# A change to a kernel

A Trainium2 kernel in raw Bass. Each change is traced through the code before it is run; then its result is given, and at the end why.

## The inputs

From the reference program:

~~~python
kernel_name = 'mk_decoder_preln_d1_seqx_r4_597c94'
~~~

The reference program's inputs, by name, type and shape:

~~~text
x: float32 [16, 256, 256]
ctx_1024: float32 [16, 256, 256]
mask_BxS2_bf0: bool [16, 256]
L0_attn_W_qk: float32 [256, 256]
L0_attn_W_v: float32 [256, 256]
L0_attn_alibi_slope: float32 [1]
L0_xattn_wq: float32 [256, 256]
L0_xattn_wk: float32 [256, 256]
L0_xattn_wv: float32 [256, 256]
L0_xattn_wfc: float32 [256, 256]
L0_ffn_w_gate: float32 [256, 8]
L0_ffn_w_gate_up: float32 [8, 256, 2048]
L0_ffn_w_down: float32 [8, 1024, 256]
~~~

## The kernel

This version passes the check below. Parts that the changes do not touch are left out, as marked.

~~~python
from contextlib import ExitStack
import numpy as np
import concourse.bass as bass
from concourse import mybir
F32 = mybir.dt.float32
F16 = mybir.dt.float16
U32 = mybir.dt.uint32
I32 = mybir.dt.int32
U8 = mybir.dt.uint8
ALU = mybir.AluOpType
ACT = mybir.ActivationFunctionType
AX = mybir.AxisListType
B, S, D = 16, 256, 256
P = 128
NT = S // P
NC = D // P
H, HD = 16, 16
HJ = H // 2
E, F, TOPK = 8, 1024, 2
EPS_LN, EPS_GATE = 1e-5, 1e-9
SCALE = float(D) ** -0.5
HSCALE = float(HD) ** -0.5
# ... lines 23 to 26 left out
SLOT = 128
STREAMS = 4
# ... lines 29 to 38 stand in the diff
DUMMY = E * REGION
ENTRIES = DUMMY + SLOT
FP = 4
ROW, GATE = range(2)
FC = F // P
# ... lines 44 to 46 left out
CHUNK = 1024
CHUNKS = 3
LOCKED = 256
GU_CHUNKS = 2 * F * NC // CHUNK
def decoder_layer(nc, x, ctx_t_in, mask, mask_t_in, w_qk, w_v, slope, wq, wk, wv, wfc, w_gate, w_gu, w_down, out):
    with ExitStack() as stack:
        def sb(name, shape, dt=F32):
            return stack.enter_context(nc.sbuf_tensor(name, shape, dt))
# ... lines 55 to 61 left out
        def sems(name, n=2):
            return [sem(f"{name}{i}") for i in range(n)]
        entries = nc.dram_tensor("entries", [ENTRIES, 2], F32, kind="Internal").ap()
        normed = nc.dram_tensor("normed", [B * S + SLOT, D], F32, kind="Internal").ap()
        gu_split = nc.dram_tensor("gu_split", [E, P, 2, NC * 2 * F], F16, kind="Internal").ap()
        down_split = nc.dram_tensor("down_split", [E, P, 2, FC * D], F16, kind="Internal").ap()
# ... lines 68 to 82 left out
        x_res = sb("x_res", [P, B * NT, D])
# ... lines 84 to 118 left out
        region0 = sb("region0", [P, E])
        count = sb("count", [1, E])
        count_i = sb("count_i", [1, E], I32)
        slots_i = sb("slots_i", [1, E], I32)
        slots_f = sb("slots_f", [1, E])
        slots_left = sb("slots_left", [1, E])
        one_e = sb("one_e", [1, E])
        slot_end = sb("slot_end", [1, E])
        early_past = sb("early_past", [1, E + 1])
# ... lines 128 to 144 stand in the diff
        w_piece = ab("w_piece", [P, 2, CHUNKS, CHUNK])
        w_scaled = ab("w_scaled", [P, CHUNKS, CHUNK])
        w_halves = ab("w_halves", [P, CHUNKS, 2, CHUNK], F16)
        w_raw = w_scaled[:].rearrange("p i c -> p (i c)")[:, 0:6 * NC * D].rearrange("p (i c n) -> p i c n", i=6, c=NC)
        fill_i = ab("fill_i", [P, ENTRIES // P], I32)
# ... lines 150 to 184 left out
        wgu_sb, wd_sb = [], []
# ... lines 186 to 188 left out
        rows = sb("rows", [P, STREAMS, D])
        GAP = 2720
        sb("under_wfc", [P, GAP], U8)
        rows_hi = sb("rows_hi", [P, 2, NC, SLOT], F16)
        rows_lo = sb("rows_lo", [P, 2, NC, SLOT], F16)
        silu_g = sb("silu_g", [P, 2, 2 * SLOT])
        act_t = sb("act_t", [P, 2, 2 * SLOT])
# ... lines 196 to 201 stand in the diff
        front = [bank(f"front{i}") for i in range(2)]
        tail = bank("tail")
        gu_ring = front + t_ring
# ... lines 205 to 210 left out
        down_banks = [s_ring[0], pv]
        rows_bank = s_ring[1]
        consts_loaded, slope_loaded, gate_loaded = map(sem, "consts_loaded slope_loaded gate_loaded".split())
        raw_loaded = sems("raw_loaded", 6)
        pool_const = sem("pool_const")
# ... lines 216 to 221 left out
        x_loaded, ctx_loaded = sems("x_loaded"), sems("ctx_loaded")
# ... lines 223 to 231 left out
        k_stacked, q_stacked = sems("k_stacked"), sems("q_stacked")
        K_STACKS, Q_STACKS = 7, 4
        s_ps, smax, nmt_ps, nmt_sb = map(sem, "s_ps smax nmt_ps nmt_sb".split())
        max_stacked = sems("max_stacked")
# ... lines 236 to 243 left out
        scattered, entry_free, normed_out = sems("scattered"), sem("entry_free"), sems("normed_out")
        piece_in = sems("piece_in")
        piece_hi, piece_split, piece_out = map(sem, "piece_hi piece_split piece_out".split())
# ... lines 247 to 252 stand in the diff
        zeroed, pads_out, stream_out, k_zeroed, ones_set = map(sem, "zeroed pads_out stream_out k_zeroed ones_set".split())
        act_passed, vec_passed, pool_passed = map(sem, "act_passed vec_passed pool_passed".split())
# ... lines 255 to 270 left out
        def _(sp):
# ... lines 272 to 292 left out
            def store_stream(c):
                sp.wait_ge(x2_sb, c + 1)
                sp.dma_start(out[bass.ds(c * S, S)].rearrange("(t p) d -> p t d", p=P),
                             x_res[:, bass.ds(c * NT, NT)]).then_inc(stream_out, 16)
# ... lines 297 to 313 left out
            def store_pieces(b, k, p):
                sp.wait_ge(piece_split, CHUNKS * b + CHUNKS)
                for i in range(CHUNKS):
                    q = p * CHUNKS + i
                    if q < GU_CHUNKS:
                        to = gu_split[bass.ds(k, 1), :, :, q * CHUNK:(q + 1) * CHUNK]
                    else:
                        to = down_split[bass.ds(k, 1), :, :, (q - GU_CHUNKS) * CHUNK:(q - GU_CHUNKS + 1) * CHUNK]
                    sp.dma_start(to.rearrange("e p a n -> p (e a) n"), w_halves[:, i]).then_inc(piece_out, 16)
# ... lines 323 to 349 left out
            def q_rows(half, at, p):
                sp.dma_start(q_stack[at:at + Q_ROWS, p], half[:].rearrange("p c q -> p (c q)")).then_inc(q_stacked[p], 16)
# ... lines 352 to 415 left out
            attention_loop(sp, first_fronts, iteration)
            def entries_at(s, j):
# ... lines 418 to 427 stand in the diff
            for j in range(STREAMS):
                entries_at(j, j)
            sp.wait_ge(piece_out, 16 * CHUNKS * B)
            first = expert(0)
            load_gate_up(first, 0)
# ... lines 433 to 454 left out
            def slot(s, j, weights, ahead):
                if weights:
                    e, new = expert(s + STREAMS), other(s + STREAMS)
                    sp.wait_ge(gu_ps, FP * s + FP)
                    load_gate_up(e, j, new)
                    sp.wait_ge(down_ps, s + 1)
# ... lines 461 to 477 stand in the diff
            def rsqrt_norm1(n):
                pool.wait_ge(ln1_var, n + 1)
# ... lines 480 to 492 left out
            nc.gpsimd.memset(ident[:], 0.0).then_inc(pool_const, 1)
            nc.gpsimd.memset(tri[:], 1.0).then_inc(pool_const, 1)
            nc.gpsimd.memset(half_neg[:], -0.5).then_inc(pool_const, 1)
            nc.gpsimd.iota(iota_e[:], pattern=[[1, E]], base=0, channel_multiplier=0,
                           allow_small_or_imprecise_dtypes=True).then_inc(pool_const, 1)
            nc.gpsimd.iota(region0[:], pattern=[[REGION, E]], base=0, channel_multiplier=0,
                           allow_small_or_imprecise_dtypes=True).then_inc(pool_const, 1)
            nc.gpsimd.iota(ids[:], pattern=[[S, B], [P, NT], [0, TOPK]], base=0, channel_multiplier=1,
# ... lines 501 to 519 stand in the diff
                                    pattern=[[1, P]], channel_multiplier=-1).then_inc(pool_const, 1)
            def alibi_select():
                pool.wait_ge(alibi_set, 1)
                nc.gpsimd.affine_select(out=alibi[:, 0:P], in_=alibi[:, 0:P], compare_op=ALU.is_ge, fill=NEG, base=0,
                                        pattern=[[-1, P]], channel_multiplier=1).then_inc(alibi_masked, 1)
                nc.gpsimd.affine_select(out=alibi[:, P:P + S], in_=alibi[:, P:P + S], compare_op=ALU.is_ge, fill=NEG,
                                        base=P, pattern=[[-1, S]], channel_multiplier=1).then_inc(alibi_masked, 1)
# ... lines 527 to 529 left out
            def scatter_part(p, i):
                nc.gpsimd.indirect_dma_start(
                    out=entries, out_offset=bass.IndirectOffsetOnAxis(ap=pos_i[:, p, i:i + 1], axis=0),
                    in_=entry[:, p, i], in_offset=None).then_inc(scattered[p], 16)
# ... lines 534 to 544 left out
            def rest(src, halves, ready, lo, n):
                pool.wait_ge(ready, n + 1)
                nc.gpsimd.tensor_tensor(halves[:, LO], src[:], halves[:, HI], ALU.subtract).then_inc(lo, 1)
# ... lines 548 to 592 left out
            def fill_entries():
                pool.wait_ge(fill_step, 3)
                nc.gpsimd.dma_start(entries.rearrange("(p j) w -> p j w", p=P), fill[:]).then_inc(scattered[1], FILL)
# ... lines 596 to 627 left out
            def gather(s, j):
                known = EARLY_TOKENS * S if isinstance(s, int) and s < EARLY else B * S + SLOT
                pool.wait_ge(row_sb, s + 1)
                if not isinstance(s, int) or s >= STREAMS:
                    pool.wait_ge(rt_ps, s - STREAMS + 1)
                pool.sem_inc(pool_passed, 1)
# ... lines 634 to 639 stand in the diff
                    pool.wait_ge(y_out, 16 * s)
                pool.sem_inc(pool_passed, 1)
                nc.gpsimd.indirect_dma_start(
                    out=out, out_offset=bass.IndirectOffsetOnAxis(ap=place_i[:, j:j + 1], axis=0),
                    in_=y_sb[:, j], in_offset=None, compute_op=ALU.add).then_inc(y_out, 16)
# ... lines 645 to 654 left out
            def behind_gates(s, f):
                pool.wait_ge(gu_ps, FP * s + f + 1)
# ... lines 657 to 670 left out
            def results(s):
                scatter_results(s, s % STREAMS, s // STREAMS)
            for s in range(2 * STREAMS):
# ... lines 674 to 683 left out
                if s == 3:
                    pool.wait_ge(stream_out, 16 * B)
# ... lines 686 to 698 left out
                if s == 7:
# ... lines 700 to 702 left out
                    results(5)
                gather(s + STREAMS, s % STREAMS)
            results(6)
            results(7)
            for p in range(2):
                pool.wait_ge(normed_out[p], 16 * (B // 2 + 1))
            with pool.Fori(2, GROUPS - 1) as g:
# ... lines 710 to 718 stand in the diff
                return nc.scalar.activation(to, frm, ACT.Copy)
            def as_chunks(bank_):
                return bank_[:].rearrange("p (c n) -> p c n", c=NC)
            act.wait_ge(ones_set, 1)
            for p in range(2):
                nc.scalar.activation(k_stack[:, p].rearrange("p r j q -> p (r j q)").bitcast(F32),
                                     ones[:, 0:1].to_broadcast([P, HJ * S]), ACT.Copy, scale=0.0).then_inc(k_zeroed, 1)
# ... lines 726 to 776 left out
            def h_exp(b, g, r):
# ... lines 778 to 783 left out
                nc.scalar.activation(probs_t[:, g % 2, r], t_ring[r][:].rearrange("p (j q) -> p j q", j=2),
                                     ACT.Exp, bias=mask_bias[:, g % 2, bass.ds(b, 1)]).then_inc(exp_sb, 1)
# ... lines 786 to 928 left out
            def act_round(s, f):
                act.wait_ge(act_sb, FP * s + f + 1)
                if not isinstance(s, int) or s > 0:
                    if f < FP - 1:
                        act.wait_ge(act_used, (FP - 1) * (s - 1) + f + 1)
                    else:
                        act.wait_ge(down_ps, s)
                copy(act_hi[:, f], act_t[:, f % 2]).then_inc(ahi_sb, 1)
            def result(s, j):
                act.wait_ge(down_ps, s + 1)
                act.wait_ge(place_sb, s + 1)
                if not isinstance(s, int) or s >= STREAMS:
                    act.wait_ge(y_out, 16 * (s - STREAMS + 1))
                nc.scalar.activation(y_sb[:, j], down_banks[j % 2][:, 0:D], ACT.Copy, scale=slot_gate[:, j:j + 1]
                                     ).then_inc(y0_sb, 1)
# ... lines 944 to 950 left out
            def slot(s, j, ahead):
                first = isinstance(s, int) and s == 0
                for f in range(FP):
                    act.wait_ge(gu_ps, FP * s + f + 1)
                    if not first or f >= 2:
                        act.wait_ge(act_sb, FP * s + f - 1)
                    nc.scalar.activation(silu_g[:, f % 2], gu_ring[f][:, 0:2 * SLOT], ACT.Silu,
                                         scale=1 / (WSCALE * RSCALE)).then_inc(silu_sb, 1)
                    if f >= 1:
                        act_round(s, f - 1)
                    if f == 1 and ahead:
                        rows_round(s + 1, 1 - j % 2)
                    if f == 2 and j % 2 == 1:
                        result(s - 1, j - 1)
                    if isinstance(s, int):
                        last_tail(s, f)
                act_round(s, FP - 1)
# ... lines 968 to 987 left out
            for s in range(2 * STREAMS):
                slot(s, s % STREAMS, True)
# ... lines 990 to 998 stand in the diff
                vec.sem_inc(vec_passed, 1)
                for t in range(NT):
# ... lines 1001 to 1008 left out
            def variance(k, mo, ve, step, var):
                vec.wait_ge(step, LN_STEPS * k + 2)
                nc.vector.tensor_scalar(ve, mo[:, :, 1], EPS_LN, None, ALU.add).then_inc(var, 1)
# ... lines 1012 to 1059 left out
            def f_q(n):
                vec.wait_ge(qhi_sb, n + 1)
                nc.vector.scalar_tensor_tensor(q_lo[:], bank_b(n)[:].rearrange("p (c n) -> p c n", c=NC),
                                               HSCALE * UNSCALE, q_hi[:], ALU.mult, ALU.subtract).then_inc(qlo_sb, 1)
            def f_k(n):
                vec.wait_ge(khi_sb, n + 1)
                nc.vector.scalar_tensor_tensor(k_lo[:], bank_b(n)[:].rearrange("p (c n) -> p c n", c=NC), UNSCALE,
                                               k_hi[:], ALU.mult, ALU.subtract).then_inc(klo_sb, 1)
            def h_max(s, n0, n1):
                for n in range(n0, n1):
                    vec.wait_ge(s_ps, 16 * s + n + 1)
                    nc.vector.tensor_reduce(nmax[:, n // HJ, :, n % HJ],
                                            s_ring[n % 2][:].rearrange("p (r k) -> p r k", r=2),
                                            AX.X, ALU.max, negate=True).then_inc(smax, 1)
# ... lines 1074 to 1091 left out
            def t_add(c):
                vec.wait_ge(fc_ps, c + 1)
                nc.vector.scalar_tensor_tensor(residual(c), tail[:].rearrange("p (t d) -> p t d", t=NT), UNSCALE,
                                               residual(c), ALU.mult, ALU.add).then_inc(x2_sb, 1)
# ... lines 1096 to 1112 left out
            def t_gate_max(c):
                vec.wait_ge(gate_ps, c + 1)
                nc.vector.tensor_reduce(lmax[:], gate_logits(), AX.X, ALU.max).then_inc(gate_step, 1)
            def t_shift(c):
                vec.wait_ge(gate_step, GATE_STEPS * c + 1)
                nc.vector.tensor_tensor(logits[:], gate_logits(), lmax[:].unsqueeze(2).to_broadcast([P, NT, E]),
                                        ALU.subtract).then_inc(logits_sb, 1)
# ... lines 1120 to 1122 left out
            def t_sum(c):
                vec.wait_ge(gexp_sb, c + 1)
                nc.vector.tensor_reduce(gsum[:], gexp[:], AX.X, ALU.add).then_inc(gate_step, 1)
# ... lines 1126 to 1142 left out
            def t_den(c):
                vec.wait_ge(gate_step, GATE_STEPS * c + 6)
                nc.vector.tensor_tensor(gden[:], top_v[:, :, 0], top_v[:, :, 1], ALU.add).then_inc(gate_step, 1)
            def t_index_f(c):
                vec.wait_ge(gate_step, GATE_STEPS * c + 8)
                nc.vector.tensor_copy(top_f[:], top_i[:, :, 0:TOPK]).then_inc(gate_step, 1)
# ... lines 1149 to 1161 left out
            def t_chosen(c):
                vec.wait_ge(gate_step, GATE_STEPS * c + 13)
                nc.vector.tensor_tensor(chosen[:], onehot[:, :, 0], onehot[:, :, 1], ALU.add).then_inc(chosen_sb, 1)
# ... lines 1165 to 1303 left out
            nc.vector.memset(row_const[:, 2], 0.0)
            nc.vector.memset(ones[:], 1.0).then_inc(ones_set, 1)
# ... lines 1306 to 1311 stand in the diff
            f_aggr1(0)
            f_var1(0)
# ... lines 1314 to 1319 left out
            def weight_rest(i):
                vec.wait_ge(w_hi, i + 1)
                nc.vector.scalar_tensor_tensor(w_split[:, i, LO], w_raw[:, i], PSCALE, w_split[:, i, HI],
                                               ALU.mult, ALU.subtract).then_inc(w_lo, 1)
            def query_zero():
                nc.vector.memset(q_stack[:], 0.0).then_inc(q_zeroed, 1)
            def masks():
                vec.wait_ge(consts_loaded, 16 * CONST_LOADS)
                nc.vector.tensor_scalar(mask_h[:], mask_u8[:], MASK_K, None, ALU.mult).then_inc(mask_rows_set, 1)
# ... lines 1329 to 1338 stand in the diff
                vec.wait_ge(fill_step, 2)
                nc.vector.tensor_scalar(fill[:, :, ROW], fill_i[:], float(B * S), None, ALU.add
# ... lines 1341 to 1387 left out
            def then(ins):
                step[0] += 1
                ins.then_inc(slot_step, 1)
                vec.wait_ge(slot_step, step[0])
# ... lines 1392 to 1394 left out
            def slots_of(added):
                if added:
                    then(nc.vector.tensor_scalar(count[:], count[:], float(added), None, ALU.add))
                then(nc.vector.tensor_copy(count_i[:], count[:]))
                then(nc.vector.tensor_scalar(slots_i[:], count_i[:], SLOT.bit_length() - 1, None,
                                             ALU.arith_shift_right))
                then(nc.vector.tensor_copy(slots_f[:], slots_i[:]))
# ... lines 1402 to 1409 left out
            def experts(n0, n):
                at = slice(n0, n0 + n)
# ... lines 1412 to 1414 left out
            def slot_firsts(n0, n):
                at = slice(n0, n0 + n)
# ... lines 1417 to 1419 left out
            def early_table(part):
# ... lines 1421 to 1431 left out
                if part == 2:
                    experts(0, EARLY)
                    slot_firsts(0, EARLY)
                    then(nc.vector.tensor_copy(slot_tab[:, 0, 0:EARLY], slot_r1[:, 0:EARLY]))
                    nc.vector.memset(slot_tab[:, 2, 0:STREAMS], 1)
                    nc.vector.tensor_tensor(slot_tab[:, 2, STREAMS:EARLY], slot_ec[:, STREAMS:EARLY],
                                            slot_ec[:, 0:EARLY - STREAMS], ALU.not_equal).then_inc(table_sb, 1)
# ... lines 1439 to 1445 stand in the diff
                    then(nc.vector.tensor_tensor(jump_use[:], early_used[:, 1:E + 1], slots_f[:], ALU.subtract))
                if part == 2:
                    jumps(LATE)
                    experts(EARLY, LATE)
# ... lines 1450 to 1462 stand in the diff
                                               RSCALE, rows_hi[:, p], ALU.mult, ALU.subtract).then_inc(rlo_sb, 1)
            def act_rest(s, f):
# ... lines 1465 to 1471 stand in the diff
                if not isinstance(s, int) or s >= STREAMS:
# ... lines 1473 to 1478 stand in the diff
                vec.wait_ge(place_sb, s + 1)
                if not isinstance(s, int) or s >= STREAMS:
                    vec.wait_ge(y_out, 16 * (s - STREAMS + 1))
                nc.vector.tensor_scalar(y_sb[:, j], down_banks[j % 2][:, 0:D], slot_gate[:, j:j + 1], None, ALU.mult
                                        ).then_inc(y1_sb, 1)
            def last_tail(s, f):
# ... lines 1485 to 1497 left out
                    t_place(B - 1, 1)
                if s == 5 and f > 1:
# ... lines 1500 to 1505 stand in the diff
                    vec.wait_ge(silu_sb, FP * s + f + 1)
                    if not first or f >= 2:
                        vec.wait_ge(alo_sb, FP * s + f - 1)
                    nc.vector.scalar_tensor_tensor(act_t[:, f % 2], gu_ring[f][:, 2 * SLOT:4 * SLOT],
                                                   ASCALE / (WSCALE * RSCALE), silu_g[:, f % 2], ALU.mult, ALU.mult
                                                   ).then_inc(act_sb, 1)
                    if f >= 1:
# ... lines 1513 to 1520 stand in the diff
                    if f == 3:
                        slot_places(s, j)
                        if more:
                            slot_rows(s + STREAMS, j, g + 1)
                act_rest(s, FP - 1)
# ... lines 1526 to 1549 left out
                t_choose(b - 1, 0)
            last_maxima()
# ... lines 1552 to 1562 stand in the diff
                return nc.tensor.transpose(to, frm, ident[0:frm.shape[0], 0:frm.shape[0]])
            def transpose_tiles(bank_, src):
                for t in range(NT):
                    for c in range(NC):
# ... lines 1567 to 1575 left out
            def project(bank_, src, w, t, products, start=False, stop=False):
                for i, (a, r) in enumerate(products):
                    for c in range(NC):
                        o = nc.tensor.matmul(bank_[:, t * D:(t + 1) * D], src[:, r, c, t * P:(t + 1) * P],
                                             w_split[:, w, a, c], start=(start and i == 0 and c == 0),
# ... lines 1581 to 1587 stand in the diff
            def f_xnt(n):
                pe.wait_ge(ln1_done, n + 1)
# ... lines 1590 to 1958 left out
            def gate_up(s, j, f):
                if not isinstance(s, int) or s > 0:
                    pe.wait_ge(act_sb, FP * (s - 1) + f + 1)
                elif f == 0:
                    pe.wait_ge(on_sb, 2 * B - 2)
                elif f == 1:
                    pe.wait_ge(qlo_sb, B)
# ... lines 1966 to 1973 stand in the diff
                                             r[:, j % 2, c], start=(i == 0), stop=(i == len(products) - 1))
                o.then_inc(gu_ps, 1)
            def down(s, j, g, f):
                pe.wait_ge(alo_sb, FP * s + f + 1)
                if f == 0:
# ... lines 1979 to 1981 left out
                    elif isinstance(s, int) and s == 1:
                        pe.wait_ge(on_sb, 2 * B)
# ... lines 1984 to 1989 stand in the diff
                        o = nc.tensor.matmul(down_banks[j % 2][:, 0:D], a[:, f, k * SLOT:(k + 1) * SLOT],
                                             wd_sb[j][:, w, tile_ * D:(tile_ + 1) * D], start=(tile_ == 0 and i == 0),
                                             stop=(tile_ == FC - 1 and i == len(products) - 1))
                o.then_inc(down_ps if f == FP - 1 else act_used, 1)
# ... lines 1994 to 2009 left out
            def slot(s, j, g, ahead):
                if not isinstance(s, int) or s > 0:
                    pe.wait_ge(rlo_sb, s + 1)
                    pe.wait_ge(wgu_in[j], 16 * g + 16)
                for f in range(FP):
                    if not isinstance(s, int) or s > 0 or f > 1:
                        gate_up(s, j, f)
                    if isinstance(s, int):
                        last_tail(s, f)
                    if ahead and f == 1:
                        rows_transposed(s + 1, (j + 1) % STREAMS, g + (j + 1) // STREAMS)
                    if f >= 2:
                        down(s, j, g, f - 2)
                    elif not isinstance(s, int) or s > 0:
                        down(s - 1, (j - 1) % STREAMS, g - (0 if j else 1), FP - 2 + f)
# ... lines 2025 to 2055 left out
            for s in range(2 * STREAMS):
                slot(s, s % STREAMS, s // STREAMS, True)
# ... lines 2058 to 2064 stand in the diff
def kernel(x, ctx_1024, mask_BxS2_bf0, L0_attn_W_qk, L0_attn_W_v, L0_attn_alibi_slope, L0_xattn_wq, L0_xattn_wk,
           L0_xattn_wv, L0_xattn_wfc, L0_ffn_w_gate, L0_ffn_w_gate_up, L0_ffn_w_down):
    import concourse.bacc as bacc
    from concourse.bass_utils import run_bass_kernel_spmd
    def by_head(w):
        return w.T.reshape(D, 2, HJ // 2, 2, HD).transpose(0, 3, 1, 4, 2).reshape(D, D)
# ... lines 2071 to 2082 left out
~~~

## The check

Each version is built for the chip and then run in the instruction-level simulator with its race detector on. The run must end, and the outputs must be finite and agree with the reference within bounds. A version can fail by a data race, a semaphore race, a deadlock, NaN or inf, wrong values, a read of memory that it has not written, or a refusal by the build. The simulator fills memory that was never written with NaN and refuses most reads of bytes that still belong to an earlier tile.

## Change 1, to the kernel above

~~~diff
--- before.py
+++ after.py
@@ -29,10 +29,13 @@
 EARLY = 16
 EARLY_TOKENS = 13
 EARLY_STRIDE = 13
-NSLOT = B * S * TOPK // SLOT + E - 1
-GROUPS = (NSLOT + STREAMS - 1) // STREAMS
-TABLE = GROUPS * STREAMS
-LATE = TABLE - EARLY
+HALF = SLOT // 2
+MIXED = E * HALF // SLOT
+FULL = B * S * TOPK // SLOT
+NSLOT = FULL + MIXED
+GROUPS = NSLOT // STREAMS
+LATE = NSLOT - EARLY
+assert MIXED == STREAMS and NSLOT == GROUPS * STREAMS
 assert EARLY == 4 * STREAMS
 assert EARLY_STRIDE * (STREAMS - 1) + EARLY // STREAMS <= (EARLY_TOKENS * S * TOPK - E * (SLOT - 1)) // SLOT
 REGION = B * S + SLOT
@@ -128,17 +131,43 @@
         early_used = sb("early_used", [1, E + 1])
         jump = sb("jump", [1, E])
         jump_use = sb("jump_use", [1, E])
-        slot_id = sb("slot_id", [1, TABLE])
-        slot_order = sb("slot_order", [1, TABLE])
+        slot_id = sb("slot_id", [1, NSLOT])
+        slot_order = sb("slot_order", [1, NSLOT])
         past = sb("past", [1, LATE, E])
         past_jump = sb("past_jump", [1, LATE, E])
-        slot_e = sb("slot_e", [1, TABLE])
-        slot_ec = sb("slot_ec", [1, TABLE])
-        slot_r = sb("slot_r", [1, TABLE])
-        slot_r1 = sb("slot_r1", [1, TABLE])
-        slot_r2 = sb("slot_r2", [1, TABLE])
-        slot_tab = sb("slot_tab", [1, 3, TABLE], I32)
-        slot_entry = sb("slot_entry", [P, TABLE, 2])
+        slot_e = sb("slot_e", [1, NSLOT])
+        slot_ec = sb("slot_ec", [1, NSLOT])
+        slot_r = sb("slot_r", [1, NSLOT])
+        slot_r1 = sb("slot_r1", [1, NSLOT])
+        slot_r2 = sb("slot_r2", [1, NSLOT])
+        slot_tab = sb("slot_tab", [1, 3, NSLOT], I32)
+        units_i = sb("units_i", [1, E], I32)
+        odd_i = sb("odd_i", [1, E], I32)
+        odd_f = sb("odd_f", [1, E])
+        odd_end = sb("odd_end", [1, E])
+        odd_row = sb("odd_row", [1, E + 1])
+        odd_jump = sb("odd_jump", [1, E])
+        pairs_over = sb("pairs_over", [1, 1])
+        half_id = sb("half_id", [1, 2 * MIXED])
+        half_add = sb("half_add", [1, MIXED, 2])
+        half_q = sb("half_q", [1, 2 * MIXED])
+        half_past = sb("half_past", [1, 2 * MIXED, E])
+        half_jump = sb("half_jump", [1, 2 * MIXED, E])
+        half_r = sb("half_r", [1, 2 * MIXED])
+        half_r1 = sb("half_r1", [1, 2 * MIXED])
+        half_e = sb("half_e", [1, 2 * MIXED])
+        half_ec = sb("half_ec", [1, 2 * MIXED])
+        is_pair = sb("is_pair", [1, MIXED])
+        pair_r = sb("pair_r", [1, MIXED, 2])
+        pair_r1 = sb("pair_r1", [1, MIXED, 2])
+        pair_e = sb("pair_e", [1, MIXED, 2])
+        pair_r2 = sb("pair_r2", [1, MIXED, 2])
+        pair_e1 = sb("pair_e1", [1, MIXED, 2])
+        half_last = sb("half_last", [1, MIXED, 2])
+        half_tab = sb("half_tab", [1, 3, MIXED, 2], I32)
+        entry_b = sb("entry_b", [HALF, MIXED, 2])
+        place_b = sb("place_b", [HALF, STREAMS], U32)
+        slot_entry = sb("slot_entry", [P, NSLOT, 2])
         row_i = sb("row_i", [P, STREAMS], U32)
         place_i = sb("place_i", [P, STREAMS], U32)
         slot_gate = sb("slot_gate", [P, STREAMS])
@@ -196,6 +225,15 @@
         act_hi = sb("act_hi", [P, FP, 2 * SLOT], F16)
         act_lo = sb("act_lo", [P, FP, 2 * SLOT], F16)
         y_sb = sb("y_sb", [P, STREAMS, D])
+        second = x_res[:].rearrange("p t d -> p (t d)").bitcast(F16)
+        wgu_b = [second[:, 0:2 * NC * 2 * F].rearrange("p (a n) -> p a n", a=2)]
+        wd_b = [second[:, 2 * NC * 2 * F:2 * (NC * 2 * F + FC * D)].rearrange("p (a n) -> p a n", a=2)]
+        for i in range(1, 3):
+            wgu_b.append(sb(f"wgu_b{i}", [P, 2, NC * 2 * F], F16)[:])
+        wd_b.append(sb("wd_b1", [P, 2, FC * D], F16)[:])
+        wd_b.append(second[:, 2 * (NC * 2 * F + FC * D):].rearrange("p (a n) -> p a n", a=2))
+        def second_of(m):
+            return m % 3
         s_ring = [bank(f"s_ring{i}") for i in range(2)]
         t_ring = [bank(f"t_ring{i}") for i in range(2)]
         pv = bank("pv")
@@ -247,6 +285,7 @@
         slot_step, table_sb, fill_step = map(sem, "slot_step table_sb fill_step".split())
         entry_in, row_sb, place_sb, y_out = sems("entry_in", STREAMS), sem("row_sb"), sem("place_sb"), sem("y_out")
         rows_in, wgu_in, wd_in = sems("rows_in", STREAMS), sems("wgu_in", STREAMS), sems("wd_in", STREAMS)
+        wgu_b_in, wd_b_in = sems("wgu_b_in", 3), sems("wd_b_in", 3)
         rt_ps, rhi_sb, rlo_sb, gu_ps, silu_sb, act_sb = map(
             sem, "rt_ps rhi_sb rlo_sb gu_ps silu_sb act_sb".split())
         ahi_sb, alo_sb, down_ps, y0_sb, y1_sb, act_used = map(sem, "ahi_sb alo_sb down_ps y0_sb y1_sb act_used".split())
@@ -418,10 +457,31 @@
                 row = sp.value_load(slot_tab[0:1, 0, bass.ds(s, 1)], min_val=0, max_val=DUMMY)
                 sp.dma_start(slot_entry[:, bass.ds(s, 1)], entries[bass.ds(row, SLOT)].rearrange("(t p) w -> p t w", p=P)
                              ).then_inc(entry_in[j], 16)
+            def half_entries_at(s, j):
+                for h in range(2):
+                    row = sp.value_load(half_tab[0:1, 0, s - FULL, h:h + 1], min_val=0, max_val=DUMMY)
+                    sp.dma_start(slot_entry[HALF * h:HALF * h + HALF, s:s + 1],
+                                 entries[bass.ds(row, HALF)].rearrange("(t p) w -> p t w", p=HALF)
+                                 ).then_inc(entry_in[j], 16)
+                sp.dma_start(entry_b[:, s - FULL:s - FULL + 1],
+                             entries[bass.ds(row, HALF)].rearrange("(t p) w -> p t w", p=HALF)
+                             ).then_inc(entry_in[j], 16)
             def expert(s):
+                if isinstance(s, int) and s >= FULL:
+                    return sp.value_load(half_tab[0:1, 1, s - FULL, 0:1], min_val=0, max_val=E - 1)
                 return sp.value_load(slot_tab[0:1, 1, bass.ds(s, 1)], min_val=0, max_val=E - 1)
             def other(s):
+                if isinstance(s, int) and s >= FULL:
+                    return sp.value_load(half_tab[0:1, 2, s - FULL, 0:1], min_val=0, max_val=1)
                 return sp.value_load(slot_tab[0:1, 2, bass.ds(s, 1)], min_val=0, max_val=1)
+            def load_second(m):
+                e, i = sp.value_load(half_tab[0:1, 1, m, 1:2], min_val=0, max_val=E - 1), second_of(m)
+                if m >= 3:
+                    sp.wait_ge(gu_ps, FP * (FULL + m - 3) + FP)
+                sp.dma_start(wgu_b[i], gu_split[bass.ds(e, 1)].rearrange("e p a n -> p (e a) n")).then_inc(wgu_b_in[i], 16)
+                if m >= 3:
+                    sp.wait_ge(down_ps, FULL + m - 3 + 1)
+                sp.dma_start(wd_b[i], down_split[bass.ds(e, 1)].rearrange("e p a n -> p (e a) n")).then_inc(wd_b_in[i], 16)
             sp.wait_ge(table_sb, 1)
             sp.wait_ge(scattered[1], 64 * (EARLY_TOKENS // 2) + 16)
             sp.wait_ge(scattered[0], 64 * (EARLY_TOKENS - EARLY_TOKENS // 2))
@@ -461,17 +521,31 @@
                     load_down(e, j, new)
                 if ahead:
                     sp.wait_ge(row_sb, s + STREAMS + 1)
-                    entries_at(s + 2 * STREAMS, j)
+                    if isinstance(s, int) and s + 2 * STREAMS >= FULL:
+                        half_entries_at(s + 2 * STREAMS, j)
+                    else:
+                        entries_at(s + 2 * STREAMS, j)
             for s in range(2 * STREAMS):
                 slot(s, s % STREAMS, True, True)
             sp.wait_ge(table_sb, 2)
             for p in range(2):
                 sp.wait_ge(scattered[p], 64 * (B // 2) + (16 if p == 1 else 0))
-            with sp.Fori(2, GROUPS - 2) as g:
-                for j in range(STREAMS):
-                    slot(STREAMS * g + j, j, True, True)
-            for s in range(TABLE - 2 * STREAMS, NSLOT - STREAMS):
-                slot(s, s % STREAMS, True, False)
+            def slots(g0, g1):
+                with sp.Fori(g0, g1) as g:
+                    for j in range(STREAMS):
+                        slot(STREAMS * g + j, j, True, True)
+            slots(2, 5)
+            sp.wait_ge(table_sb, 3)
+            sp.wait_ge(stream_out, 16 * B)
+            load_second(0)
+            slots(5, 8)
+            load_second(1)
+            slots(8, 11)
+            load_second(2)
+            slots(11, GROUPS - 3)
+            for s in range(FULL - 2 * STREAMS, FULL):
+                slot(s, s % STREAMS, True, s + STREAMS < FULL)
+            load_second(3)
         @block.gpsimd
         def _(pool):
             pool.sem_inc(entry_free, 1)
@@ -501,19 +575,25 @@
                            allow_small_or_imprecise_dtypes=True).then_inc(pool_const, 1)
             nc.gpsimd.iota(fill_i[:], pattern=[[1, ENTRIES // P]], base=0, channel_multiplier=ENTRIES // P
                            ).then_inc(pool_const, 1)
-            early, late = EARLY // STREAMS, LATE // STREAMS
+            early, late = EARLY // STREAMS, (FULL - EARLY) // STREAMS
             for to, stride in ((slot_id, EARLY_STRIDE), (slot_order, early)):
                 nc.gpsimd.iota(to[:, 0:EARLY].rearrange("a (i j) -> a i j", j=STREAMS),
                                pattern=[[1, early], [stride, STREAMS]], base=0, channel_multiplier=0,
                                allow_small_or_imprecise_dtypes=True).then_inc(pool_const, 1)
-                nc.gpsimd.iota(to[:, EARLY:TABLE].rearrange("a (i j) -> a i j", j=STREAMS),
+                nc.gpsimd.iota(to[:, EARLY:FULL].rearrange("a (i j) -> a i j", j=STREAMS),
                                pattern=[[1, late], [late, STREAMS]], base=0, channel_multiplier=0,
                                allow_small_or_imprecise_dtypes=True).then_inc(pool_const, 1)
+                nc.gpsimd.iota(to[:, FULL:NSLOT], pattern=[[1, MIXED]], base=FULL - EARLY, channel_multiplier=0,
+                               allow_small_or_imprecise_dtypes=True).then_inc(pool_const, 1)
+            nc.gpsimd.iota(half_id[:], pattern=[[1, 2 * MIXED]], base=0, channel_multiplier=0,
+                           allow_small_or_imprecise_dtypes=True).then_inc(pool_const, 1)
+            nc.gpsimd.iota(half_add[:], pattern=[[0, MIXED], [HALF, 2]], base=0, channel_multiplier=0,
+                           allow_small_or_imprecise_dtypes=True).then_inc(pool_const, 1)
             nc.gpsimd.iota(alibi[:, 0:P], pattern=[[1, P]], base=0, channel_multiplier=-1,
                            allow_small_or_imprecise_dtypes=True).then_inc(pool_const, 1)
             nc.gpsimd.iota(alibi[:, P:P + S], pattern=[[1, S]], base=-P, channel_multiplier=-1,
                            allow_small_or_imprecise_dtypes=True).then_inc(pool_const, 1)
-            pool.wait_ge(pool_const, 13)
+            pool.wait_ge(pool_const, 17)
             nc.gpsimd.affine_select(out=ident[:], in_=ident[:], compare_op=ALU.not_equal, fill=1.0, base=0,
                                     pattern=[[-1, P]], channel_multiplier=1).then_inc(pool_const, 1)
             nc.gpsimd.affine_select(out=tri[:], in_=tri[:], compare_op=ALU.is_gt, fill=0.0, base=0,
@@ -634,6 +714,14 @@
                 nc.gpsimd.indirect_dma_start(
                     out=rows[:, j], out_offset=None, in_=normed[0:known],
                     in_offset=bass.IndirectOffsetOnAxis(ap=row_i[:, j:j + 1], axis=0)).then_inc(rows_in[j], 16)
+            def scatter_halves(s, j, g):
+                pool.wait_ge((y0_sb, y1_sb)[j % 2], 2 * g + j // 2 + 1)
+                for h, places in enumerate((place_i, place_b)):
+                    half = slice(HALF * h, HALF * h + HALF)
+                    pool.wait_ge(y_out, 16 * (2 * s - FULL + h))
+                    nc.gpsimd.indirect_dma_start(
+                        out=out, out_offset=bass.IndirectOffsetOnAxis(ap=places[0:HALF, j:j + 1], axis=0),
+                        in_=y_sb[half, j], in_offset=None, compute_op=ALU.add).then_inc(y_out, 16)
             def scatter_results(s, j, g):
                 pool.wait_ge((y0_sb, y1_sb)[j % 2], 2 * g + j // 2 + 1)
                 if not isinstance(s, int) or s > 0:
@@ -710,9 +798,9 @@
                 for j in range(STREAMS):
                     gather(STREAMS * g + STREAMS + j, j)
                     scatter_results(STREAMS * g + j, j, g)
-            for s in range(TABLE - STREAMS, NSLOT):
-                results(s)
-            pool.wait_ge(y_out, 16 * NSLOT)
+            for s in range(FULL, NSLOT):
+                scatter_halves(s, s % STREAMS, s // STREAMS)
+            pool.wait_ge(y_out, 16 * (NSLOT + MIXED))
         @block.scalar
         def _(act):
             def copy(to, frm):
@@ -990,9 +1078,8 @@
             with act.Fori(2, GROUPS - 1) as g:
                 for j in range(STREAMS):
                     slot(STREAMS * g + j, j, True)
-            for s in range(TABLE - STREAMS, NSLOT):
+            for s in range(FULL, NSLOT):
                 slot(s, s % STREAMS, s + 1 < NSLOT)
-            result(NSLOT - 1, (NSLOT - 1) % STREAMS)
         @block.vector
         def _(vec):
             def stats_of(src, st, step):
@@ -1306,6 +1393,7 @@
             nc.vector.memset(one_e[:], 1.0)
             nc.vector.memset(early_past[:], float(EARLY))
             nc.vector.memset(early_used[:], 0.0)
+            nc.vector.memset(odd_row[:], float(DUMMY))
             nc.vector.memset(xn3[:, 1, 0], 0.0).then_inc(zeroed, 1)
             nc.vector.memset(v_aug[:, 0], 0.0).then_inc(slot_step, 1)
             f_stats1(0, 0, 0)
@@ -1329,10 +1417,10 @@
                 nc.vector.tensor_scalar(mask_bias[:], mask_t8[:], MASK_BIAS, None, ALU.mult).then_inc(mask_set, 1)
             def alibi_scale():
                 vec.wait_ge(slope_loaded, 16)
-                vec.wait_ge(pool_const, 15)
+                vec.wait_ge(pool_const, 19)
                 nc.vector.tensor_scalar(alibi[:], alibi[:], slope_sb[:, 0:1], None, ALU.mult).then_inc(alibi_set, 1)
             def fill_rows():
-                vec.wait_ge(pool_const, 15)
+                vec.wait_ge(pool_const, 19)
                 nc.vector.tensor_copy(next_row[:], region0[:])
                 nc.vector.memset(fill[:], 0.0).then_inc(fill_step, 1)
                 nc.vector.tensor_scalar(fill_i[:], fill_i[:], SLOT - 1, None, ALU.bitwise_and).then_inc(fill_step, 1)
@@ -1439,7 +1527,7 @@
             def late_table(part):
                 if part == 0:
                     count_rows(B)
-                    slots_of(SLOT - 1)
+                    slots_of(HALF - 1)
                 if part == 1:
                     then(nc.vector.tensor_tensor(slots_left[:], slots_f[:], early_used[:, 0:E], ALU.subtract))
                     ends_of(slots_left, EARLY, LATE)
@@ -1450,13 +1538,54 @@
                 if part == 3:
                     slot_firsts(EARLY, LATE)
                     then(nc.vector.scalar_tensor_tensor(
-                        slot_r2[:, EARLY:TABLE], early_used[:, 0:1].to_broadcast([1, LATE]), float(SLOT),
-                        slot_r1[:, EARLY:TABLE], ALU.mult, ALU.add))
-                    then(nc.vector.tensor_scalar(slot_tab[:, 0, EARLY:TABLE], slot_r2[:, EARLY:TABLE], float(DUMMY), None,
+                        slot_r2[:, EARLY:NSLOT], early_used[:, 0:1].to_broadcast([1, LATE]), float(SLOT),
+                        slot_r1[:, EARLY:NSLOT], ALU.mult, ALU.add))
+                    then(nc.vector.tensor_scalar(slot_tab[:, 0, EARLY:NSLOT], slot_r2[:, EARLY:NSLOT], float(DUMMY), None,
                                                  ALU.min))
-                    nc.vector.tensor_tensor(slot_tab[:, 2, EARLY:TABLE], slot_ec[:, EARLY:TABLE],
-                                            slot_ec[:, EARLY - STREAMS:TABLE - STREAMS], ALU.not_equal
+                    nc.vector.tensor_tensor(slot_tab[:, 2, EARLY:NSLOT], slot_ec[:, EARLY:NSLOT],
+                                            slot_ec[:, EARLY - STREAMS:NSLOT - STREAMS], ALU.not_equal
                                             ).then_inc(table_sb, 1)
+            def half_table(part):
+                if part == 0:
+                    then(nc.vector.tensor_scalar(units_i[:], count_i[:], HALF.bit_length() - 1, None,
+                                                 ALU.arith_shift_right))
+                    then(nc.vector.tensor_scalar(odd_i[:], units_i[:], 1, None, ALU.bitwise_and))
+                    then(nc.vector.tensor_copy(odd_f[:], odd_i[:]))
+                    then(nc.vector.tensor_tensor_scan(odd_end[:], one_e[:], odd_f[:], 0.0, ALU.mult, ALU.add))
+                    then(nc.vector.tensor_scalar(pairs_over[:], slot_end[:, E - 1:E], float(EARLY - FULL), 0.0,
+                                                 ALU.add, ALU.max))
+                if part == 1:
+                    then(nc.vector.scalar_tensor_tensor(half_q[:], pairs_over[:].to_broadcast([1, 2 * MIXED]), -2.0,
+                                                        half_id[:], ALU.mult, ALU.add))
+                    then(nc.vector.tensor_tensor(half_past[:], odd_end[:].unsqueeze(1).to_broadcast([1, 2 * MIXED, E]),
+                                                 half_q[:].unsqueeze(2).to_broadcast([1, 2 * MIXED, E]), ALU.is_le))
+                    then(nc.vector.scalar_tensor_tensor(odd_row[:, 0:E], slots_f[:], float(SLOT), region0[0:1],
+                                                        ALU.mult, ALU.add))
+                    then(nc.vector.tensor_tensor(odd_jump[:], odd_row[:, 1:E + 1], odd_row[:, 0:E], ALU.subtract))
+                    then(nc.vector.tensor_tensor(half_jump[:], half_past[:],
+                                                 odd_jump[:].unsqueeze(1).to_broadcast([1, 2 * MIXED, E]), ALU.mult))
+                if part == 2:
+                    then(nc.vector.tensor_reduce(half_r[:], half_jump[:], AX.X, ALU.add))
+                    then(nc.vector.tensor_scalar(half_r1[:], half_r[:], odd_row[:, 0:1], None, ALU.add))
+                    then(nc.vector.tensor_reduce(half_e[:], half_past[:], AX.X, ALU.add))
+                    then(nc.vector.tensor_scalar(half_ec[:], half_e[:], float(E - 1), None, ALU.min))
+                    then(nc.vector.tensor_scalar(is_pair[:], slot_e[:, FULL:NSLOT], float(E - 1), None, ALU.is_le))
+                    then(nc.vector.tensor_tensor(pair_r[:], slot_r2[:, FULL:NSLOT].unsqueeze(2).to_broadcast([1, MIXED, 2]),
+                                                 half_add[:], ALU.add))
+                if part == 3:
+                    odd_r = half_r1[:].rearrange("a (m h) -> a m h", h=2)
+                    odd_e = half_ec[:].rearrange("a (m h) -> a m h", h=2)
+                    taken = is_pair[:].unsqueeze(2).to_broadcast([1, MIXED, 2])
+                    then(nc.vector.tensor_tensor(pair_r1[:], pair_r[:], odd_r, ALU.subtract))
+                    then(nc.vector.tensor_tensor(pair_e[:], slot_ec[:, FULL:NSLOT].unsqueeze(2).to_broadcast([1, MIXED, 2]),
+                                                 odd_e, ALU.subtract))
+                    then(nc.vector.tensor_tensor(pair_r2[:], pair_r1[:], taken, ALU.mult))
+                    then(nc.vector.tensor_tensor(pair_e1[:], pair_e[:], taken, ALU.mult))
+                    then(nc.vector.tensor_tensor(half_tab[:, 0], pair_r2[:], odd_r, ALU.add))
+                    then(nc.vector.tensor_tensor(half_last[:], pair_e1[:], odd_e, ALU.add))
+                    then(nc.vector.tensor_copy(half_tab[:, 1], half_last[:]))
+                    nc.vector.tensor_tensor(half_tab[:, 2, :, 0], half_last[:, :, 0], slot_ec[:, FULL - STREAMS:FULL],
+                                            ALU.not_equal).then_inc(table_sb, 1)
             def rows_rest(s, p):
                 vec.wait_ge(rhi_sb, s + 1)
                 nc.vector.scalar_tensor_tensor(rows_lo[:, p], rows_bank[:, 0:D].rearrange("p (c n) -> p c n", c=NC),
@@ -1465,7 +1594,7 @@
                 vec.wait_ge(ahi_sb, FP * s + f + 1)
                 nc.vector.tensor_tensor(act_lo[:, f], act_t[:, f % 2], act_hi[:, f], ALU.subtract).then_inc(alo_sb, 1)
             def slot_rows(s, j, g):
-                vec.wait_ge(entry_in[j], 16 * g + 16)
+                vec.wait_ge(entry_in[j], 16 * g + (48 if isinstance(s, int) and s >= FULL else 16))
                 vec.sem_inc(vec_passed, 1)
                 nc.vector.tensor_copy(row_i[:, j:j + 1], slot_entry[:, bass.ds(s, 1), ROW]).then_inc(row_sb, 1)
             def slot_places(s, j):
@@ -1473,6 +1602,8 @@
                     vec.wait_ge(y_out, 16 * (s - STREAMS + 1))
                 vec.sem_inc(vec_passed, 1)
                 nc.vector.tensor_copy(place_i[:, j:j + 1], slot_entry[:, bass.ds(s, 1), ROW])
+                if isinstance(s, int) and s >= FULL:
+                    nc.vector.tensor_copy(place_b[:, j:j + 1], entry_b[:, s - FULL:s - FULL + 1, ROW])
                 nc.vector.tensor_copy(slot_gate[:, j:j + 1], slot_entry[:, bass.ds(s, 1), GATE]).then_inc(place_sb, 1)
             def result(s, j):
                 vec.wait_ge(down_ps, s + 1)
@@ -1500,6 +1631,8 @@
                     late_table(f - 2)
                 if s == 6 and f < 2:
                     late_table(f + 2)
+                if s == 7:
+                    half_table(f)
             def slot(s, j, g, more, ahead):
                 first = isinstance(s, int) and s == 0
                 for f in range(FP):
@@ -1513,8 +1646,7 @@
                         act_rest(s, f - 1)
                     if f == 1 and ahead:
                         rows_rest(s + 1, 1 - j % 2)
-                    last = isinstance(s, int) and s == NSLOT - 1
-                    if f == (1 if last else 2) and j % 2 == 0 and not first:
+                    if f == 2 and j % 2 == 0 and not first:
                         result(s - 1, (j - 1) % STREAMS)
                     if isinstance(s, int):
                         last_tail(s, f)
@@ -1552,11 +1684,12 @@
             last_attention()
             for s in range(2 * STREAMS):
                 slot(s, s % STREAMS, s // STREAMS, True, True)
-            with vec.Fori(2, GROUPS - 1) as g:
+            with vec.Fori(2, GROUPS - 2) as g:
                 for j in range(STREAMS):
                     slot(STREAMS * g + j, j, g, True, True)
-            for s in range(TABLE - STREAMS, NSLOT):
-                slot(s, s % STREAMS, s // STREAMS, False, s + 1 < NSLOT)
+            for s in range(FULL - STREAMS, NSLOT):
+                slot(s, s % STREAMS, s // STREAMS, s < FULL, s + 1 < NSLOT)
+            result(NSLOT - 1, (NSLOT - 1) % STREAMS)
         @block.tensor
         def _(pe):
             def transpose(to, frm):
@@ -1581,7 +1714,7 @@
                                              stop=(stop and i == len(products) - 1 and c == NC - 1))
                 return o
             OF_HI, OF_LO = ((HI, HI), (LO, HI)), ((HI, LO),)
-            pe.wait_ge(pool_const, 15)
+            pe.wait_ge(pool_const, 19)
             def weights(n, w):
                 if isinstance(n, int) and n == 0:
                     pe.wait_ge(w_lo, w + 1)
@@ -1966,8 +2099,20 @@
                 else:
                     pe.wait_ge(exp_sb, 16 * B - 3 + f)
                 products = [(c, w, r) for c in range(NC) for w, r in ((HI, rows_hi), (HI, rows_lo), (LO, rows_hi))]
+                mixed = isinstance(s, int) and s >= FULL
+                if mixed and f == 0:
+                    pe.wait_ge(wgu_b_in[second_of(s - FULL)], 16 * ((s - FULL) // 3) + 16)
                 for part in range(4):
                     half, tile_ = part // 2, 2 * f + part % 2
+                    if mixed:
+                        for h, w_ in enumerate((wgu_sb[j], wgu_b[second_of(s - FULL)])):
+                            to = part * SLOT + h * HALF
+                            for i, (c, w, r) in enumerate(products):
+                                at = c * 2 * F + half * F + tile_ * P
+                                o = nc.tensor.matmul(gu_ring[f][:, to:to + HALF], w_[:, w, at:at + P],
+                                                     r[:, j % 2, c, h * HALF:h * HALF + HALF], start=(i == 0),
+                                                     stop=(i == len(products) - 1))
+                        continue
                     for i, (c, w, r) in enumerate(products):
                         at = c * 2 * F + half * F + tile_ * P
                         o = nc.tensor.matmul(gu_ring[f][:, part * SLOT:(part + 1) * SLOT], wgu_sb[j][:, w, at:at + P],
@@ -1984,6 +2129,20 @@
                     else:
                         pe.wait_ge((y0_sb, y1_sb)[j % 2], 2 * g + j // 2)
                 products = ((act_hi, HI), (act_lo, HI), (act_hi, LO))
+                mixed = isinstance(s, int) and s >= FULL
+                if mixed and f == 0:
+                    pe.wait_ge(wd_b_in[second_of(s - FULL)], 16 * ((s - FULL) // 3) + 16)
+                if mixed:
+                    for k in range(2):
+                        for i, (a, w) in enumerate(products):
+                            tile_ = 2 * f + k
+                            for h, w_ in enumerate((wd_sb[j], wd_b[second_of(s - FULL)])):
+                                at = k * SLOT + h * HALF
+                                o = nc.tensor.matmul(down_banks[j % 2][HALF * h:HALF * h + HALF, 0:D], a[:, f, at:at + HALF],
+                                                     w_[:, w, tile_ * D:(tile_ + 1) * D], start=(tile_ == 0 and i == 0),
+                                                     stop=(tile_ == FC - 1 and i == len(products) - 1))
+                    o.then_inc(down_ps if f == FP - 1 else act_used, 1)
+                    return
                 for k in range(2):
                     for i, (a, w) in enumerate(products):
                         tile_ = 2 * f + k
@@ -2058,7 +2217,7 @@
             with pe.Fori(2, GROUPS - 1) as g:
                 for j in range(STREAMS):
                     slot(STREAMS * g + j, j, g, True)
-            for s in range(TABLE - STREAMS, NSLOT):
+            for s in range(FULL, NSLOT):
                 slot(s, s % STREAMS, s // STREAMS, s + 1 < NSLOT)
             for f in range(FP - 2, FP):
                 down(NSLOT - 1, (NSLOT - 1) % STREAMS, GROUPS - 1, f)
~~~

### Trace

1. Hunks in order.
 - Constants: FULL=8192/128=64, MIXED=4, NSLOT=68, GROUPS=17, LATE=52; TABLE goes.
 - Tables shrink to 68; `odd_*`, `half_*`, `pair_*`, `half_tab`, `entry_b`, `place_b` are new.
 - `wgu_b`/`wd_b`: three second weight sets, partly over `x_res`. Six semaphores `wgu_b_in`, `wd_b_in`.
 - SP: `half_entries_at`, `expert`/`other` for s>=64, `load_second`, split loops.
 - Pool: four more iotas, `pool_const` thresholds 17 and 19, `scatter_halves`, new final count.
 - Act: the tail runs 64..67 and the trailing `result` goes.
 - Vector: `odd_row` memset, `slots_of(HALF - 1)`, `half_table`, a 48 wait, the `place_b` copy, no `last` case, a trailing `result`.
 - PE: 64-wide halves in `gate_up` and `down`, a shorter tail.

2. Table capacity. Units per expert are ceil(count/64). The total is at most 128+7=135. With p pairs and o odd halves, 2p+o<=135, so p+ceil(o/2)<=68. Since o<=8, p is at least 60, and all odd halves fit in 8 half places. Extremes: p=64, o=7 gives seven halves in four mixed slots; p=67, o=1 gives `pairs_over`=3 and q=6-6=0 at m=3, h=0. No token is lost.

3. `slots_f` is (count+63)>>7, which is units>>1; `units_i` reads the same raised `count_i` >>6, and `odd_i` is its low bit. The odd half starts at `region0 + slots_f*128`, the next unit after the pairs. `odd_row[8]` keeps DUMMY from the memset, so q past all odds lands on DUMMY, and DUMMY+64 stays inside ENTRIES. `pairs_over` = `slot_end[E-1]` + 16 - 64 needs `slot_end` to be the running sum of `slots_left`; `ends_of` is left out. The late ids start at 0 (iota `base=0`), which agrees with that reading, and ids 48..51 sit at 64..67.

4. Select step. `is_pair` is `slot_e <= 7`; `(pair_r1*taken)+odd_r` gives pair or odd row, exact below 2^24. `pair_r` adds 0 or 64. Do steps read unfinished results? Each goes through `then`, which waits on `slot_step`; the last op reads `half_last` after a `then`. `half_tab[:, 2, :, 1]` is never written, but `other` reads only index 0.

5. `pool_const`: old 13 plus two (FULL ranges, one per loop turn) plus `half_id` and `half_add` is 17; two selects make 19. Each printed wait agrees. Vector reads `half_id` after its wait for 19.

6. SP trips. Static s=0..7; loops cover g=2..13, s=8..55, whose `entries_at(s+8)` ends at 63. Static 56..59 call `half_entries_at` for 64..67; 56..63 load weights for 60..67. `half_tab` is read only after `table_sb` 3, which Vector posts at s=7, f=3. Vector reaches that from slots whose entries and weights came from earlier SP code, so SP can wait there.

7. `entry_in[j]`: 16 groups give 256, three DMAs add 48, so 304. Vector at s=60..63 passes g+1=16: 16*16+48=304. Could the new increments meet the wait for 256? SP issues them after `row_sb` s+5, so row 60 (for s=56) was already read. Closed.

8. `wgu_b[0]` lies over `x_res`: 32*256*4=32768 bytes = 16384 fp16; 8192 + 4096 + 4096 fills it exactly. Could the load overwrite live residuals? SP waits `stream_out` 16*B, so the stores have read it, and `table_sb` 3, whose counts follow from every chunk's gate and hence from its norm. Some of those readers are left out, but their results feed the counts.

9. `load_second(3)` reuses set 0: it waits `gu_ps` 4*64+4=260 and `down_ps` 65, when slot 64 has finished. It follows slot 63's loads, so PE has the stream weights for 64..67. PE waits 16, 16, 16, 32 for m=0..3. Slot 64's last down is issued in PE slot 65, ahead of slot 67's wait. No cycle.

10. PE gate-up. Each 64-column group runs all six products before the next start. The Trainium skill's PSUM page says a start clears the written bits of the whole bank, not the data; earlier groups are complete, so nothing is lost. In `down` the two halves are open at once in one bank. Does h=1's start damage h=0? That page gives the zero region as bank × written quadrants: partitions 0-63 and 64-127 are disjoint. Output start 64 with M=64 is a legal column tile. `o` is set before each increment.

11. Tail. Act does results 64 (s=65) and 66 (s=67). Vector does 63 (s=64), 65 (s=66), and 67 afterwards. PE finishes `down(67)` at g=16. Vector's loop ends at g=14 (s=59), then 60..67; `slot_rows` reaches 67. PE and Act loop g=2..15, then 64..67. Pool gathers up to 67 and scatters 8..63 in its loop.

12. `scatter_halves`: waits are 16*(2s-64+h): s=64 gives 64 and 65, s=67 gives 70 and 71; the end is 72*16. Could a token under both experts collide in a slot? The halves are separate DMAs with a full wait between, which the Trainium skill's DMA page asks for with accumulates. Fill rows are `&127` of consecutive entries, so unique within a half. Vector's y waits for s<=67 reach only 16*64, all posted by single scatters.

13. `place_b` is copied before `slot_gate`'s `place_sb` increment, as `place_i` is; `result` waits `place_sb`, and Pool waits that result's semaphore. `entry_b` landed with the 48. Its offsets start at partition 0, and y's source at 64. The absent `pool_passed` increment has no printed waiter.

14. Space: the added weights take 16+16+8 KiB, and small tables net about 0.8 KiB (1288 added, 448 removed). The total cannot be formed, since the arena and weight allocations are left out. Six more semaphores likewise. Shapes of the loads agree: [128,2,4096] and [128,2,2048].

15. Weighing: no printed line gives a fault. The riskiest new access is the weight load over `x_res`, closed by `sp.wait_ge(stream_out, 16 * B)` with `sp.wait_ge(table_sb, 3)`; next are the two open halves in `down`, closed by disjoint quadrants. What remains is build space in unseen lines. A pass is expected.

Verdict before the run: it passes the check (chance of passing: 78 in 100).

### Result

The version passed the check. It also gave the right result on a Trainium2 chip.

## Why change 1 passed

A near version deadlocked:

~~~text
DeadlockException: Deadlock detected!
simulate(): machine quiescent with 5 timeline(s) still parked — deadlock:
  The program has branches, so an instruction said to be still to come may never run.
  Core 0: PL is stuck at I-3995 (EventSemaphore, just before kernel.py:722): y1_sb (Sem245) is 33 and must be >= 34. Everything found on this core that adds to it has run; DVE I-7960 (TensorScalarPtr, kernel.py:1614) is the last in program order.
  Core 0: PE is stuck at I-13207 (EventSemaphore, just after kernel.py:2142): barrier_Pool_Activation_PE_DVE_SP_release (Sem97) is 0 and must be >= 1. PL I-13214 (EventSemaphore) would add 4, but comes 8 instructions after I-3995, where PL is stuck.
[cut]
~~~

From that version to this one:

~~~diff
--- before.py
+++ after.py
@@ -1081,5 +1081,4 @@
             for s in range(FULL, NSLOT):
                 slot(s, s % STREAMS, s + 1 < NSLOT)
-            result(NSLOT - 1, (NSLOT - 1) % STREAMS)
         @block.vector
         def _(vec):
@@ -1648,6 +1647,5 @@
                     if f == 1 and ahead:
                         rows_rest(s + 1, 1 - j % 2)
-                    last = isinstance(s, int) and s == NSLOT - 1
-                    if f == (1 if last else 2) and j % 2 == 0 and not first:
+                    if f == 2 and j % 2 == 0 and not first:
                         result(s - 1, (j - 1) % STREAMS)
                     if isinstance(s, int):
@@ -1692,4 +1690,5 @@
             for s in range(FULL - STREAMS, NSLOT):
                 slot(s, s % STREAMS, s // STREAMS, s < FULL, s + 1 < NSLOT)
+            result(NSLOT - 1, (NSLOT - 1) % STREAMS)
         @block.tensor
         def _(pe):
~~~

The place where the near version broke was the last slot's result. `NSLOT` falls from 71 to 68, so the last slot moves from 70 (j=2, even) to 67 (j=3, odd). Even results are ScalarE's and raise `y0_sb`; odd ones are VectorE's and raise `y1_sb`. Each engine's slot loop issues the result of the slot before, so slot 67 needs one call after the loop, on the engine of its parity.

For s=67, `scatter_halves` runs `pool.wait_ge((y0_sb, y1_sb)[j % 2], 2 * g + j // 2 + 1)`: `y1_sb`, 2*16+1+1 = 34. Slots 0 to 67 hold 34 odd ones. The slot loops cover 33, up to slot 65. The VectorE line `result(NSLOT - 1, (NSLOT - 1) % STREAMS)` gives the 34th.

The near version kept that call on ScalarE, where it raises `y0_sb`, and had none on VectorE. The message matches: PL parked with "y1_sb (Sem245) is 33 and must be >= 34", everything that adds to it already run, DVE I-7960 the last. PE at the barrier is a consequence: the Pool instruction that would release it comes after I-3995. The deciding rule, that a wait needs its own semaphore's increments, comes from the code's counts and the message. This version passed the check and was right on a Trainium2 chip.

The trace in hindsight. The forecast was right. Step 11 decided it: it gives results 64 and 66 to ScalarE, and 63, 65 "and 67 afterwards" to VectorE, which is the division the near version broke. It did not carry this on to the `y1_sb` total of 34 against the wait; that count holds.

One detail is false: step 1 gives PE "a shorter tail", but its static tail grows from three slots (68 to 70) to four (64 to 67), while `GROUPS` falls from 18 to 17. The forecast did not rest on it, and step 11 has the range right. 

Step 14's 1288 bytes added and 448 removed recount correctly. Its open question of build space is settled by the result, as the version built and ran. Step 3 rested on the left-out `ends_of`, and step 8 on left-out readers of `x_res`; the simulator and chip runs found no fault from either with these inputs. Other inputs were not run.

To carry over. When a change to the slot count flips the parity of the last slot, check that the result issued after the loop moves to the engine whose semaphore the final scatter waits on, and count that semaphore's increments to the last wait.
